# Moving the key-query product stage of the recurrence from the vector engine to GpSimd

A Trainium2 kernel in raw Bass, reviewed for correctness before it was run.

## The reference

~~~python
import numpy as np
import jax
import jax.numpy as jnp
def _softmax(x, axis=-1):
    return jax.nn.softmax(x, axis=axis)
def _gelu(x):
    return jax.nn.gelu(x, approximate=True)
def _silu(x):
    return jax.nn.silu(x)
def _sigmoid(x):
    return jax.nn.sigmoid(x)
def _layernorm(x, axis=-1, eps=1e-05):
    m = jnp.mean(x, axis=axis, keepdims=True)
    v = jnp.var(x, axis=axis, keepdims=True)
    return (x - m) / jnp.sqrt(v + eps)
def _scatter_add(tgt, idx, src, axis=0):
    return tgt.at[idx].add(src)
def _segment_sum(src, seg, n):
    return jax.ops.segment_sum(src, seg, n)
kernel_name = 'mk_prb_d1_jaxref_r8_e60e9e'
def setup_inputs(seed: int=0):
    np.random.seed(seed)
    _w = jnp.asarray
    def _L0_attn_setup():
        import jax, jax.numpy as jnp
        import numpy as np
        from jax import lax
        B, T, D = (2, 128, 256)
        H, DK, DV = (16, 128, 128)
        K_CONV = 4
        def _causal_dwconv(y, w, b):
            yc = y.transpose(0, 2, 1)
            out = lax.conv_general_dilated(yc, w, (1,), [(w.shape[-1] - 1, 0)], feature_group_count=yc.shape[1], dimension_numbers=('NCH', 'OIH', 'NCH'))
            return (out + b[None, :, None]).transpose(0, 2, 1)
        def _recurrence(q, k, v, a, beta):
            def step(S, xs):
                q_t, k_t, v_t, a_t, b_t = xs
                Sk = jnp.einsum('bhvk,bhk->bhv', S, k_t)
                S = a_t[..., None] * S - (b_t[..., None] * (Sk - v_t))[..., None] * k_t[:, :, None, :]
                o_t = jnp.einsum('bhvk,bhk->bhv', S, q_t)
                return (S, o_t)
            tfirst = lambda u: jnp.moveaxis(u, 1, 0)
            S0 = jnp.zeros((q.shape[0], q.shape[2], v.shape[3], q.shape[3]), q.dtype)
            _, o = lax.scan(step, S0, (tfirst(q), tfirst(k), tfirst(v), tfirst(a), tfirst(beta)))
            return jnp.moveaxis(o, 0, 1)
        def _forward(x, Wq, Wk, Wv, Wa, ba, Wb, bb, conv_q_w, conv_q_b, conv_k_w, conv_k_b, conv_v_w, conv_v_b, Wg, ln_g, ln_b, Wo):
            B_, T_, _ = x.shape
            q = jax.nn.silu(_causal_dwconv(x @ Wq.T, conv_q_w, conv_q_b))
            k = jax.nn.silu(_causal_dwconv(x @ Wk.T, conv_k_w, conv_k_b))
            v = jax.nn.silu(_causal_dwconv(x @ Wv.T, conv_v_w, conv_v_b))
            q = q.reshape(B_, T_, H, DK)
            k = k.reshape(B_, T_, H, DK) * DK ** (-0.5)
            v = v.reshape(B_, T_, H, DV)
            a = jax.nn.sigmoid(x @ Wa.T + ba).reshape(B_, T_, H, DV)
            beta = jax.nn.sigmoid(x @ Wb.T + bb)
            o = _recurrence(q, k, v, a, beta)
            mu = o.mean(-1, keepdims=True)
            var = ((o - mu) ** 2).mean(-1, keepdims=True)
            o = (o - mu) * lax.rsqrt(var + 1e-05) * ln_g + ln_b
            g = jax.nn.sigmoid(x @ Wg.T).reshape(B_, T_, H, DV)
            o = (o * g).reshape(B_, T_, H * DV)
            return o @ Wo.T
        key = jax.random.key(seed)
        ks = jax.random.split(key, 12)
        s = 0.02
        w = lambda k, shape: jax.random.normal(k, shape, jnp.float32) * s
        return {'x': jax.random.normal(ks[0], (B, T, D), jnp.float32), 'Wq': w(ks[1], (H * DK, D)), 'Wk': w(ks[2], (H * DK, D)), 'Wv': w(ks[3], (H * DV, D)), 'Wa': w(ks[4], (H * DV, D)), 'ba': jnp.zeros((H * DV,), jnp.float32), 'Wb': w(ks[5], (H, D)), 'bb': jnp.zeros((H,), jnp.float32), 'conv_q_w': w(ks[6], (H * DK, 1, K_CONV)), 'conv_q_b': jnp.zeros((H * DK,), jnp.float32), 'conv_k_w': w(ks[7], (H * DK, 1, K_CONV)), 'conv_k_b': jnp.zeros((H * DK,), jnp.float32), 'conv_v_w': w(ks[8], (H * DV, 1, K_CONV)), 'conv_v_b': jnp.zeros((H * DV,), jnp.float32), 'Wg': w(ks[9], (H * DV, D)), 'ln_g': jnp.ones((DV,), jnp.float32), 'ln_b': jnp.zeros((DV,), jnp.float32), 'Wo': w(ks[10], (D, H * DV))}
    _L0_attn_in = _L0_attn_setup()
    def _L0_ffn_setup():
        import jax, jax.numpy as jnp
        import numpy as np
        B, L, D = (2, 128, 256)
        E, TOP_K, RANK, DFF = (8, 2, 8, 688)
        def _lora(x, A, Bm, scale):
            return x @ A @ Bm * scale
        def _expert_lora(x, A, Bm, w, scale):
            xA = jnp.einsum('bld,edr->bler', x, A)
            xAB = jnp.einsum('bler,erd->bled', xA, Bm) * scale
            return (xAB * w).sum(axis=2)
        key = jax.random.key(seed)
        ks = jax.random.split(key, 18)
        r = lambda k, s, sc: jax.random.normal(k, s, dtype=jnp.float32) * sc
        inv_d = 1.0 / np.sqrt(D)
        inv_f = 1.0 / np.sqrt(DFF)
        return {'x': r(ks[0], (B, L, D), 1.0), 'W_router': r(ks[1], (D, E), inv_d), 'W_gate': r(ks[2], (D, DFF), inv_d), 'W_up': r(ks[3], (D, DFF), inv_d), 'W_down': r(ks[4], (DFF, D), inv_f), 'sA_gate': r(ks[5], (D, RANK), inv_d), 'sB_gate': r(ks[6], (RANK, DFF), 0.02), 'sA_up': r(ks[7], (D, RANK), inv_d), 'sB_up': r(ks[8], (RANK, DFF), 0.02), 'sA_down': r(ks[9], (DFF, RANK), inv_f), 'sB_down': r(ks[10], (RANK, D), 0.02), 'A_gate': r(ks[11], (E, D, RANK), inv_d), 'B_gate': r(ks[12], (E, RANK, DFF), 0.02), 'A_up': r(ks[13], (E, D, RANK), inv_d), 'B_up': r(ks[14], (E, RANK, DFF), 0.02), 'A_down': r(ks[15], (E, DFF, RANK), inv_f), 'B_down': r(ks[16], (E, RANK, D), 0.02), 'expert_bias': jnp.zeros((E,), dtype=jnp.float32)}
    _L0_ffn_in = _L0_ffn_setup()
    _d = {'L0_attn_x': _L0_attn_in['x'], 'L0_attn_Wq': _L0_attn_in['Wq'], 'L0_attn_Wk': _L0_attn_in['Wk'], 'L0_attn_Wv': _L0_attn_in['Wv'], 'L0_attn_Wa': _L0_attn_in['Wa'], 'L0_attn_ba': _L0_attn_in['ba'], 'L0_attn_Wb': _L0_attn_in['Wb'], 'L0_attn_bb': _L0_attn_in['bb'], 'L0_attn_conv_q_w': _L0_attn_in['conv_q_w'], 'L0_attn_conv_q_b': _L0_attn_in['conv_q_b'], 'L0_attn_conv_k_w': _L0_attn_in['conv_k_w'], 'L0_attn_conv_k_b': _L0_attn_in['conv_k_b'], 'L0_attn_conv_v_w': _L0_attn_in['conv_v_w'], 'L0_attn_conv_v_b': _L0_attn_in['conv_v_b'], 'L0_attn_Wg': _L0_attn_in['Wg'], 'L0_attn_ln_g': _L0_attn_in['ln_g'], 'L0_attn_ln_b': _L0_attn_in['ln_b'], 'L0_attn_Wo': _L0_attn_in['Wo'], 'L0_ffn_W_router': _L0_ffn_in['W_router'], 'L0_ffn_W_gate': _L0_ffn_in['W_gate'], 'L0_ffn_W_up': _L0_ffn_in['W_up'], 'L0_ffn_W_down': _L0_ffn_in['W_down'], 'L0_ffn_sA_gate': _L0_ffn_in['sA_gate'], 'L0_ffn_sB_gate': _L0_ffn_in['sB_gate'], 'L0_ffn_sA_up': _L0_ffn_in['sA_up'], 'L0_ffn_sB_up': _L0_ffn_in['sB_up'], 'L0_ffn_sA_down': _L0_ffn_in['sA_down'], 'L0_ffn_sB_down': _L0_ffn_in['sB_down'], 'L0_ffn_A_gate': _L0_ffn_in['A_gate'], 'L0_ffn_B_gate': _L0_ffn_in['B_gate'], 'L0_ffn_A_up': _L0_ffn_in['A_up'], 'L0_ffn_B_up': _L0_ffn_in['B_up'], 'L0_ffn_A_down': _L0_ffn_in['A_down'], 'L0_ffn_B_down': _L0_ffn_in['B_down'], 'L0_ffn_expert_bias': _L0_ffn_in['expert_bias']}
    _x0 = _d['L0_attn_x']
    _d['L0_attn_x'] = jax.random.normal(jax.random.fold_in(jax.random.key(seed), 1), (4, 512, 256), dtype=_x0.dtype)
    del _x0
    return _d
def reference(L0_attn_x, L0_attn_Wq, L0_attn_Wk, L0_attn_Wv, L0_attn_Wa, L0_attn_ba, L0_attn_Wb, L0_attn_bb, L0_attn_conv_q_w, L0_attn_conv_q_b, L0_attn_conv_k_w, L0_attn_conv_k_b, L0_attn_conv_v_w, L0_attn_conv_v_b, L0_attn_Wg, L0_attn_ln_g, L0_attn_ln_b, L0_attn_Wo, L0_ffn_W_router, L0_ffn_W_gate, L0_ffn_W_up, L0_ffn_W_down, L0_ffn_sA_gate, L0_ffn_sB_gate, L0_ffn_sA_up, L0_ffn_sB_up, L0_ffn_sA_down, L0_ffn_sB_down, L0_ffn_A_gate, L0_ffn_B_gate, L0_ffn_A_up, L0_ffn_B_up, L0_ffn_A_down, L0_ffn_B_down, L0_ffn_expert_bias):
    def _L0_attn_ref(x, Wq, Wk, Wv, Wa, ba, Wb, bb, conv_q_w, conv_q_b, conv_k_w, conv_k_b, conv_v_w, conv_v_b, Wg, ln_g, ln_b, Wo):
        import jax, jax.numpy as jnp
        import numpy as np
        from jax import lax
        B, T, D = (2, 128, 256)
        H, DK, DV = (16, 128, 128)
        K_CONV = 4
        def _causal_dwconv(y, w, b):
            yc = y.transpose(0, 2, 1)
            out = lax.conv_general_dilated(yc, w, (1,), [(w.shape[-1] - 1, 0)], feature_group_count=yc.shape[1], dimension_numbers=('NCH', 'OIH', 'NCH'))
            return (out + b[None, :, None]).transpose(0, 2, 1)
        def _recurrence(q, k, v, a, beta):
            def step(S, xs):
                q_t, k_t, v_t, a_t, b_t = xs
                Sk = jnp.einsum('bhvk,bhk->bhv', S, k_t)
                S = a_t[..., None] * S - (b_t[..., None] * (Sk - v_t))[..., None] * k_t[:, :, None, :]
                o_t = jnp.einsum('bhvk,bhk->bhv', S, q_t)
                return (S, o_t)
            tfirst = lambda u: jnp.moveaxis(u, 1, 0)
            S0 = jnp.zeros((q.shape[0], q.shape[2], v.shape[3], q.shape[3]), q.dtype)
            _, o = lax.scan(step, S0, (tfirst(q), tfirst(k), tfirst(v), tfirst(a), tfirst(beta)))
            return jnp.moveaxis(o, 0, 1)
        def _forward(x, Wq, Wk, Wv, Wa, ba, Wb, bb, conv_q_w, conv_q_b, conv_k_w, conv_k_b, conv_v_w, conv_v_b, Wg, ln_g, ln_b, Wo):
            B_, T_, _ = x.shape
            q = jax.nn.silu(_causal_dwconv(x @ Wq.T, conv_q_w, conv_q_b))
            k = jax.nn.silu(_causal_dwconv(x @ Wk.T, conv_k_w, conv_k_b))
            v = jax.nn.silu(_causal_dwconv(x @ Wv.T, conv_v_w, conv_v_b))
            q = q.reshape(B_, T_, H, DK)
            k = k.reshape(B_, T_, H, DK) * DK ** (-0.5)
            v = v.reshape(B_, T_, H, DV)
            a = jax.nn.sigmoid(x @ Wa.T + ba).reshape(B_, T_, H, DV)
            beta = jax.nn.sigmoid(x @ Wb.T + bb)
            o = _recurrence(q, k, v, a, beta)
            mu = o.mean(-1, keepdims=True)
            var = ((o - mu) ** 2).mean(-1, keepdims=True)
            o = (o - mu) * lax.rsqrt(var + 1e-05) * ln_g + ln_b
            g = jax.nn.sigmoid(x @ Wg.T).reshape(B_, T_, H, DV)
            o = (o * g).reshape(B_, T_, H * DV)
            return o @ Wo.T
        return _forward(x, Wq, Wk, Wv, Wa, ba, Wb, bb, conv_q_w, conv_q_b, conv_k_w, conv_k_b, conv_v_w, conv_v_b, Wg, ln_g, ln_b, Wo)
    def _L0_ffn_ref(x, W_router, W_gate, W_up, W_down, sA_gate, sB_gate, sA_up, sB_up, sA_down, sB_down, A_gate, B_gate, A_up, B_up, A_down, B_down, expert_bias):
        import jax, jax.numpy as jnp
        import numpy as np
        B, L, D = (2, 128, 256)
        E, TOP_K, RANK, DFF = (8, 2, 8, 688)
        def _lora(x, A, Bm, scale):
            return x @ A @ Bm * scale
        def _expert_lora(x, A, Bm, w, scale):
            xA = jnp.einsum('bld,edr->bler', x, A)
            xAB = jnp.einsum('bler,erd->bled', xA, Bm) * scale
            return (xAB * w).sum(axis=2)
        scale = 1.0 / RANK
        logits = x @ W_router
        scores = jax.nn.sigmoid(logits)
        biased = scores + expert_bias
        _, topk_idx = jax.lax.top_k(biased, TOP_K)
        topk_scores = jnp.take_along_axis(scores, topk_idx, axis=-1)
        topk_w = topk_scores / (topk_scores.sum(-1, keepdims=True) + 1e-08)
        one_hot = jax.nn.one_hot(topk_idx, E, dtype=x.dtype)
        expert_weights = (one_hot * topk_w[..., None]).sum(axis=2)
        w = expert_weights[..., None]
        gate = x @ W_gate + _lora(x, sA_gate, sB_gate, scale) + _expert_lora(x, A_gate, B_gate, w, scale)
        up = x @ W_up + _lora(x, sA_up, sB_up, scale) + _expert_lora(x, A_up, B_up, w, scale)
        hidden = jax.nn.silu(gate) * up
        out = hidden @ W_down + _lora(hidden, sA_down, sB_down, scale) + _expert_lora(hidden, A_down, B_down, w, scale)
        return out
    x = L0_attn_x
    xn = _layernorm(x, axis=-1)
    x = x + _L0_attn_ref(xn, L0_attn_Wq, L0_attn_Wk, L0_attn_Wv, L0_attn_Wa, L0_attn_ba, L0_attn_Wb, L0_attn_bb, L0_attn_conv_q_w, L0_attn_conv_q_b, L0_attn_conv_k_w, L0_attn_conv_k_b, L0_attn_conv_v_w, L0_attn_conv_v_b, L0_attn_Wg, L0_attn_ln_g, L0_attn_ln_b, L0_attn_Wo) + _L0_ffn_ref(xn, L0_ffn_W_router, L0_ffn_W_gate, L0_ffn_W_up, L0_ffn_W_down, L0_ffn_sA_gate, L0_ffn_sB_gate, L0_ffn_sA_up, L0_ffn_sB_up, L0_ffn_sA_down, L0_ffn_sB_down, L0_ffn_A_gate, L0_ffn_B_gate, L0_ffn_A_up, L0_ffn_B_up, L0_ffn_A_down, L0_ffn_B_down, L0_ffn_expert_bias)
    return x
_drawn_inputs = setup_inputs
def setup_inputs(seed=0):
    import zlib
    import numpy as np
    out = dict(_drawn_inputs(seed))
    spreads = {'L0_attn_ba': (0.0, 0.8),
     'L0_attn_bb': (0.0, 0.8),
     'L0_attn_conv_q_b': (0.0, 0.513),
     'L0_attn_conv_k_b': (0.0, 0.509),
     'L0_attn_conv_v_b': (0.0, 0.509),
     'L0_attn_ln_g': (1.0, 0.6),
     'L0_attn_ln_b': (0.0, 0.1),
     'L0_ffn_expert_bias': (0.0, 0.8)}
    factors = {'L0_attn_Wq': 8.0,
     'L0_attn_Wk': 8.0,
     'L0_attn_Wv': 8.0,
     'L0_attn_Wa': 8.0,
     'L0_attn_Wb': 8.0,
     'L0_attn_conv_q_w': 8.0,
     'L0_attn_conv_k_w': 8.0,
     'L0_attn_conv_v_w': 8.0,
     'L0_attn_Wg': 8.0,
     'L0_ffn_W_router': 8.0,
     'L0_ffn_sA_gate': 8.0,
     'L0_ffn_sB_gate': 8.0,
     'L0_ffn_sA_up': 8.0,
     'L0_ffn_sB_up': 8.0,
     'L0_ffn_sA_down': 8.0,
     'L0_ffn_sB_down': 8.0,
     'L0_ffn_A_gate': 8.0,
     'L0_ffn_B_gate': 8.0,
     'L0_ffn_A_up': 8.0,
     'L0_ffn_B_up': 8.0,
     'L0_ffn_A_down': 8.0,
     'L0_ffn_B_down': 8.0}
    for name, (base, spread) in spreads.items():
        noise = np.random.default_rng([zlib.crc32(name.encode()), seed]).standard_normal(out[name].shape)
        drawn = base * np.exp(spread * noise) if base else spread * noise
        out[name] = jnp.asarray(drawn.astype(out[name].dtype))
    for name, factor in factors.items():
        out[name] = (out[name] * factor).astype(out[name].dtype)
    return out
~~~

## The kernel before

This version passed the check below.

Parts that the change does not touch are left out, as marked.

~~~python
from contextlib import ExitStack
import concourse.bass as bass
from concourse import mybir
F32 = mybir.dt.float32
ALU = mybir.AluOpType
ACT = mybir.ActivationFunctionType
AX = mybir.AxisListType
B, T, D, H, DH = 4, 512, 256, 16, 128
NP = B * H
NT = B * T
KC = 4
E, R, DFF = 8, 8, 688
C = 16
BL = 4
NB = C // BL
NSUP = T // C
HALO = (KC - 1) * B
NI = 2 * C
LR = E * R + R
NF = (DFF + 127) // 128
FW = (DFF + NF - 1) // NF
FT = [min(FW, DFF - FW * f) for f in range(NF)]
NX = NT // 128
CH = 512
NCH = NT // CH
OFF = [0, 7, 12, 15]
K_SCALE = float(DH) ** -0.5
HALF = NP // 2
PC = 256
NPC = NT // PC
PT_ = PC // B
PSC = PT_ // C
OSC = CH // B // C
# ... lines 34 to 40 left out
NSMALL = WR0 + 2 * E
PIECES = []
# ... lines 43 to 46 left out
NPIECE = [len(x) for x in PIECES]
NXP = 4
NWK = 2 * sum(NPIECE) + 1 + NXP
WK0 = [2 * sum(NPIECE[:m]) for m in range(NB)]
NR = 16
SLOTS = [list(range(0, 5)), list(range(5, 10)), list(range(10, 14)), list(range(14, 18))]
ADD_AT = [[(0, 0), (1, 0), (1, 1), (2, 1), (3, 2)], [(0, 1), (1, 1), (2, 0), (2, 1), (3, 2)],
          [(0, 1), (1, 1), (2, 1), (3, 2)], [(0, 1), (1, 1), (2, 1), (3, 2)]]
NQ = 3 * H // 4
JOBS, FIRST, EXTRA = [], [], []
# ... lines 57 to 62 left out
NJ = len(JOBS)
WSLOT = {"q": 0, "k": 1, "v": 2, "a": 3}
TAPS = KC - 1
def build(nc, x_tm, wqT, wkT, wvT, waT, wgT, woT, small, w_gate, w_up, w_down, a_gate, b_gate,
          a_up, b_up, a_down, b_down, out):
    def dram(name, shape):
        return nc.dram_tensor(name, shape, F32, kind="Internal").ap()
# ... lines 70 to 75 left out
    with ExitStack() as ctx:
        def sb(name, shape):
            return ctx.enter_context(nc.sbuf_tensor(name, shape, F32))
        def sem(name):
            return ctx.enter_context(nc.semaphore(name))
        XNT = sb("XNT", [128, 2, HALO + NT])
        SM = sb("SM", [128, NSMALL])
# ... lines 83 to 89 left out
        NARENA = 48256
        arena = sb("arena", [128, NARENA])
        CW = SM[:, CW0:CW0 + 3 * KC * H].rearrange("p (x i h) -> p x i h", x=3, i=KC)
        CB = SM[:, CB0:CB0 + 3 * H].rearrange("p (x h) -> p x h", x=3)
        BA = SM[:, BA0:BA0 + H]
        BB = SM[:, BB0:BB0 + H]
        LNG, LNB = SM[:, LN0:LN0 + 1], SM[:, LN0 + 1:LN0 + 2]
        WB = SM[:, WB0:WB0 + 2 * H].rearrange("p (c h) -> p c h", c=2)
        EB = SM[:, EB0:EB0 + E]
        WR = SM[:, WR0:WR0 + 2 * E].rearrange("p (c e) -> p c e", c=2)
# ... lines 100 to 106 left out
        KQST = take(PSC * NI * NP)
        KRST = take(PSC * C * NP)
        BVST = take(PSC * C * NP)
        AST = take(PSC * C * NP)
        BETA = take(PSC * C * NP)
        PRE = take(2 * 4 * (HALO + PC)).rearrange("p (s h n) -> p s h n", s=2, h=4)
        ACC = take(3 * 4 * PC).rearrange("p (s h n) -> p s h n", s=3, h=4)
        SIG = take(2 * 4 * PC).rearrange("p (s h n) -> p s h n", s=2, h=4)
# ... lines 115 to 118 left out
        S = take(NP * DH).rearrange("v (p k) -> v p k", p=NP)
        Sr = S.rearrange("v (u a r e) k -> v u r a e k", u=4, a=2, r=4)
        Xf = [take(NI * NP)]
        PTZ = take(4 * 8 * DH).rearrange("r (g s v) -> r g s v", g=4, s=8)
# ... lines 123 to 132 left out
        STR = take(2 * 4 * DH).rearrange("k (s a e v) -> k s a e v", s=2, a=2, e=2)
        Xf.append(take(NI * NP))
        KTBf.insert(0, take(2048))
        X = [x.rearrange("v (i p) -> v i p", p=NP) for x in Xf]
        KTB = [x.rearrange("r (s e k) -> r s e k", s=8, e=2) for x in KTBf]
        KQ = [x.rearrange("k (i p) -> k i p", p=NP) for x in KQf]
        KR = [x.rearrange("k (a t p) -> k a t p", a=2, p=HALF) for x in KRf]
        BV = [x.rearrange("v (t p) -> v t p", p=NP) for x in BVf]
        A = [x.rearrange("v (t p) -> v t p", p=NP) for x in Af]
        W = take(C * NP).rearrange("v (a t p) -> v a t p", a=2, p=HALF)
        PR = take(16 * NP).rearrange("k (i p) -> k i p", p=NP)
        GBD = take(2 * 24 * HALF).rearrange("r (a i p) -> r a i p", a=2, i=24)
# ... lines 145 to 147 left out
        PP = PPf.rearrange("v (p t) -> v p t", t=C)
        WHT = PPf[:, 0:256]
        TT = PPf[:, 256:256 + 7 * NP].rearrange("v (a i p) -> v a i p", a=2, i=7)
        KP = take(C * NP).rearrange("k (p t) -> k p t", t=C)
        PTf = take(8 * DH)
        PT = PTf.rearrange("r (s v) -> r s v", s=8)
        OT = take(C * NP)
        SFX = [take(NB * 3 * NP).rearrange("v (m j p) -> v m j p", m=NB, j=3) for _ in range(2)]
        ABL = [take(NB * NP).rearrange("v (m p) -> v m p", m=NB) for _ in range(2)]
        ASF = [take(NB * NP).rearrange("v (m p) -> v m p", m=NB) for _ in range(2)]
        ACH = [take(NP) for _ in range(2)]
        WGT = take(2 * H * DH).rearrange("p (c n) -> p c n", c=2)
        wgt_at = pos[0] - 2 * H * DH
        pos[0] = 0
        WO = take(H * D).rearrange("p (h d) -> p h d", h=H)
        OC = take(OSC * C * NP)
        GATE = take(H * CH).rearrange("p (h n) -> p h n", h=H)
        BASEC = take(4 * D).rearrange("p (q d) -> p q d", q=4)
        SQO = take(2 * CH).rearrange("p (s n) -> p s n", s=2)
        STD = take(2 * CH).rearrange("p (s n) -> p s n", s=2)
        RSTD = take(2 * CH).rearrange("p (s n) -> p s n", s=2)
        NRM = take(2 * CH).rearrange("p (s n) -> p s n", s=2)
        AFF = take(2 * CH).rearrange("p (s n) -> p s n", s=2)
        Z = take(2 * CH).rearrange("p (s n) -> p s n", s=2)
        YT = take(2 * CH).rearrange("p (c n) -> p c n", c=2)
# ... lines 173 to 175 left out
        XIN = take(NX * D).rearrange("p (n d) -> p n d", n=NX)
        XNf = take(NX * D)
        XN = XNf.rearrange("p (n d) -> p n d", n=NX)
        GT = XNf[:, 0:NX * 64].rearrange("p (n a b) -> p n a b", n=NX, a=E)
        EQ = XNf[:, 1024:1024 + NX * 64].rearrange("p (n a b) -> p n a b", n=NX, a=E)
        WEXP = XNf[:, 2048:2048 + NX * LR].rearrange("p (n l) -> p n l", n=NX)
        HID = XNf[:, 0:NF * CH].rearrange("p (f t) -> p f t", f=NF)
        WG = take(2 * DFF).rearrange("p (c f) -> p c f", c=2)
        WU = take(2 * DFF).rearrange("p (c f) -> p c f", c=2)
        WD = take(NF * D).rearrange("p (f d) -> p f d", f=NF)
        BG = take(DFF)
        BU = take(DFF)
        AD = take(NF * LR).rearrange("p (f l) -> p f l", f=NF)
        AG = take(2 * LR).rearrange("p (c l) -> p c l", c=2)
        AU = take(2 * LR).rearrange("p (c l) -> p c l", c=2)
        BD = take(D)
        WT = take(NT)
        XAG = take(CH)
        XAU = take(CH)
        SG = take(2 * CH).rearrange("p (s t) -> p s t", s=2)
        SQ = SG.rearrange("p s t -> p (s t)")
        HAD = take(CH)
        BASE = take(2 * D).rearrange("p (s d) -> p s d", s=2)
        ST8 = take(8 * NX).rearrange("p (k n) -> p k n", k=8)
        SC = take(NX * E).rearrange("p (n e) -> p n e", n=NX)
        BI = take(NX * E).rearrange("p (n e) -> p n e", n=NX)
        RK = take(NX * E).rearrange("p (n e) -> p n e", n=NX)
        tri = take(E * E).rearrange("p (e f) -> p e f", e=E)
        PS = ctx.enter_context(nc.psum_tensor("PS", [128, 8 * 512], F32))
# ... lines 205 to 221 left out
        kq_stored, kr_stored, bv_stored, a_stored = sem("kq_stored"), sem("kr_stored"), sem("bv_stored"), sem("a_stored")
        in_ready = [sem(f"in_ready{i}") for i in range(2)]
        zeros, sfx = sem("zeros"), sem("suffix_products")
        up_psum, s_updated, s_scaled = sem("up_psum"), sem("s_updated"), sem("s_scaled")
        st_psum, st_ready, ro_psum, x_ready = sem("st_psum"), sem("st_ready"), sem("ro_psum"), sem("x_ready")
        prod_ready, bcast_psum = sem("prod_ready"), sem("bcast_psum")
        wk_full, wk_free = sem("work_full"), sem("work_free")
        w_ready, x_decayed, wg_ready, x_step = sem("w_ready"), sem("x_decayed"), sem("wg_ready"), sem("x_step")
# ... lines 230 to 242 left out
        def _(sp):
# ... lines 244 to 260 left out
            for stored in base_stored + [kq_stored, kr_stored, bv_stored, a_stored, o_stored]:
                sp.sem_inc(stored, 16)
            with sp.Fori(0, NCH) as c:
                for q in range(4):
                    sp.wait_ge(base_ready, c * 4 + q + 1)
                    sp.dma_start(base_d[bass.ds(c * CH + 128 * q, 128), :], BASE[:, q % 2, :]).then_inc(base_stored[q % 2], 16)
            def store_chunk(c, which):
                for dst, tile, staged, count, stored in (
# ... lines 269 to 273 left out
                    sp.dma_start(dst[bass.ds(c * PSC, PSC)].rearrange("s k x -> k s x"),
                                 tile.rearrange("k (s x) -> k s x", s=PSC)).then_inc(stored, 16)
            with sp.Fori(0, NPC - 1) as c:
                store_chunk(c, slice(0, 4))
            store_chunk(NPC - 1, slice(0, 2))
            def load(n, c):
                for dst, src in ((KQf, kq_d), (KRf, kr_d), (BVf, bv_d), (Af, a_d)):
                    s = src[n] if isinstance(n, int) else src[bass.ds(n, 1)].rearrange("s k x -> k (s x)")
                    sp.dma_start(dst[c], s).then_inc(in_ready[c], 16)
            def store_outputs(n):
                sp.wait_ge(o_ready, n + 2)
# ... lines 285 to 295 left out
            sp.dma_start(WGT, wgT.rearrange("(c p) n -> p c n", p=128)).then_inc(ld_last, 16)
            with sp.Fori(0, NSUP // 2 - 1) as i:
                for c in range(2):
                    n = i * 2 + c
                    sp.wait_ge(x_step, n * C + C)
                    load(n + 2, c)
                    store_outputs(n)
            sp.wait_ge(x_step, (NSUP - 1) * C)
            load(0, 0)
            for c in range(2):
                sp.wait_ge(o_ready, NSUP - 2 + c + 2)
                sp.dma_start(o_d[NSUP - 2 + c], OT).then_inc(o_stored, 16)
            sp.wait_ge(o_stored, 16 * NSUP + 16)
            sp.wait_ge(wk_free, NWK * NSUP)
            sp.wait_ge(wk_full, NWK * NSUP + 2)
            sp.dma_start(WO, woT.rearrange("(h p) d -> p h d", p=128)).then_inc(ld_wo, 16)
            sp.dma_start(OC.rearrange("v (s x) -> v s x", s=OSC), o_d[0:OSC].rearrange("s v x -> v s x")).then_inc(oc_in, 16)
            sp.dma_start(BASEC[:, :, :], base_d[0:CH, :].rearrange("(q p) d -> p q d", p=128)).then_inc(base_in, 16)
            with sp.Fori(0, NCH - 1) as c:
                sp.wait_ge(cen_psum, c * H + H)
                sp.dma_start(OC.rearrange("v (s x) -> v s x", s=OSC), o_d[bass.ds(c * OSC + OSC, OSC)].rearrange("s v x -> v s x")).then_inc(oc_in, 16)
# ... lines 317 to 319 left out
                sp.wait_ge(out_stored, c * 64 + 64)
                sp.dma_start(BASEC[:, :, :], base_d[bass.ds(c * CH + CH, CH), :].rearrange("(q p) d -> p q d", p=128)).then_inc(base_in, 16)
            for q in range(4):
                sp.wait_ge(fin, (NCH - 1) * 4 + q + 2)
                sp.dma_start(out[(NCH - 1) * CH + 128 * q:(NCH - 1) * CH + 128 * (q + 1), :], BASEC[:, q, :]).then_inc(out_stored, 16)
            sp.wait_ge(out_stored, NCH * 64)
        @block.gpsimd
        def _(pool):
            pool.dma_start(SM[:, :], small).then_inc(ld_small, 16)
            nc.gpsimd.memset(ident[:, :], 0.0).then_inc(consts, 1)
            nc.gpsimd.memset(tri[:, :, :], 1.0).then_inc(consts, 1)
            nc.gpsimd.memset(ones[:, :], 1.0).then_inc(consts, 1)
            nc.gpsimd.memset(eps[:, :], 1e-5).then_inc(consts, 1)
            nc.gpsimd.memset(XNT[:, :, 0:HALO], 0.0).then_inc(consts, 1)
            pool.wait_ge(consts, 5)
            nc.gpsimd.affine_select(out=ident[:, :], in_=ident[:, :], compare_op=ALU.not_equal, fill=1.0,
                                    base=0, pattern=[[-1, 128]], channel_multiplier=1).then_inc(consts, 1)
            nc.gpsimd.affine_select(out=tri[:, :, :], in_=tri[:, :, :], compare_op=ALU.is_gt, fill=0.0,
                                    base=0, pattern=[[1, E], [-1, E]], channel_multiplier=0).then_inc(consts, 1)
            pool.wait_ge(job_full, NPC * NJ)
            nc.gpsimd.memset(S[:, :, :], 0.0).then_inc(zeros, 1)
        @block.scalar
        def _(act):
            act.wait_ge(consts, 4)
            for c in range(4):
                act.wait_ge(ln_var, c + 1)
                nc.scalar.activation(ST8[:, 2, 4 * c:4 * c + 4], ST8[:, 1, 4 * c:4 * c + 4], ACT.Sqrt,
                                     bias=eps[:, 0:1], scale=1.0 / D).then_inc(ln_std, 1)
                if c > 0:
                    for k in range(2):
                        act.wait_ge(xnT_psum, 2 * (c - 1) + k + 1)
                        nc.scalar.copy(XNT[:, k, HALO + CH * (c - 1):HALO + CH * c], bank(2 * (c - 1) + k)).then_inc(xnT_ready, 1)
            for k in range(2):
                act.wait_ge(xnT_psum, 6 + k + 1)
                nc.scalar.copy(XNT[:, k, HALO + CH * 3:HALO + CH * 4], bank(6 + k)).then_inc(xnT_ready, 1)
            act.wait_ge(logits, 1)
            nc.scalar.activation(SC[:, :, :], bank(0, 128).rearrange("p (n e) -> p n e", n=NX), ACT.Sigmoid).then_inc(scores, 1)
            for i in range(4):
                act.wait_ge(wT_psum, i + 1)
                nc.scalar.copy(WT[0:LR, CH * i:CH * (i + 1)], bank(1 + i)[0:LR, :]).then_inc(wT_ready, 1)
            with act.Fori(0, NCH) as c:
                for f in range(NF):
                    act.wait_ge(gu_psum, c * NF + f + 1)
# ... lines 363 to 367 left out
            for _ in range(8):
                nc.scalar.nop().then_inc(job_free, 1)
            with act.Fori(0, NPC) as c:
                def job(g):
                    kind, h0, nh = JOBS[g]
                    act.wait_ge(job_full, c * NJ + g + 1)
                    bk = bank(g % 8)
                    if kind in "ab":
                        dst, bias = (BETA, BB) if kind == "b" else (AST, BA)
                        for k in range(nh):
                            ins = nc.scalar.activation(by_head(dst, h0 + k)[:, 0], bk[:, PC * k:PC * (k + 1)].rearrange("p (t b) -> p t b", b=B),
                                                       ACT.Sigmoid, bias=bias[:, h0 + k:h0 + k + 1])
                        ins.then_inc(job_free, 1)
                    else:
                        x, h = 4 * "qkv".index(kind) + h0 // 4, h0 % 4
                        nc.scalar.copy(PRE[:, x % 2, h, :], bk[:, 0:HALO + PC])
# ... lines 384 to 417 left out
            for _ in range(8):
                nc.scalar.nop().then_inc(ptz_ready, 1)
            with act.Fori(0, NSUP // 2) as i:
                for c in range(2):
                    n = i * 2 + c
# ... lines 423 to 438 left out
                    def decay(k):
                        if k < NR:
# ... lines 441 to 446 left out
                            ins.then_inc(s_scaled, 1)
                    act.wait_ge(in_ready[c], i * 64 + 64)
                    nc.scalar.copy(KP.rearrange("k (a p) t -> k a t p", a=2), KR[c]).then_inc(kp_ready, 1)
                    act.wait_ge(o_ready, n + 1)
                    for m in range(NB):
                        for k in SLOTS[m]:
                            if m < NB - 1 and k == SLOTS[m][-1]:
                                act.wait_ge(wht_psum, n * 3 + m + 1)
                                nc.scalar.copy(WHT, bank(0, 256)).then_inc(wht_ready, 1)
# ... lines 456 to 472 left out
                    nc.scalar.copy(OT.rearrange("v (t p) -> v t p", p=NP), X[c].rearrange("v (t e) p -> v e t p", e=2)[:, 1]).then_inc(o_ready, 1)
            act.wait_ge(o_stored, 16 * NSUP + 16)
            for h in range(H):
                act.wait_ge(gate_psum, h + 1)
# ... lines 477 to 481 left out
            def project_out(c, more):
                for h in range(H + 4 if more else H + 2):
                    if h < H:
                        act.wait_ge(cen_psum, c * H + h + 1)
# ... lines 486 to 506 left out
            for q in range(4):
                gate_sigmoid(q, 4 * q + 4)
            with act.Fori(0, NCH - 1) as c:
                project_out(c, True)
            project_out(NCH - 1, False)
        @block.vector
        def _(dve):
            tt = nc.vector.tensor_tensor
            for c in range(4):
# ... lines 516 to 520 left out
                dve.wait_ge(ln_step, 5 * c + 2)
                tt(XN[:, cs, :], XIN[:, cs, :], ST8[:, 3, cs].unsqueeze(2).to_broadcast([128, 4, D]), ALU.add).then_inc(ln_step, 1)
                dve.wait_ge(ln_step, 5 * c + 3)
                tt(SQ.rearrange("p (n d) -> p n d", n=4), XN[:, cs, :], XN[:, cs, :], ALU.mult).then_inc(ln_step, 1)
# ... lines 525 to 528 left out
                dve.wait_ge(ln_step, 5 * c + 5)
                tt(XN[:, cs, :], XN[:, cs, :], ST8[:, 4, cs].unsqueeze(2).to_broadcast([128, 4, D]), ALU.mult).then_inc(xn_ready, 1)
            dve.wait_ge(consts, 7)
            nc.vector.tensor_reduce(maskG[:, :], ident[:, :].rearrange("r (j p) -> r p j", p=HALF), AX.X, ALU.add).then_inc(masks, 1)
            nc.vector.tensor_reduce(mask8[:, :], ident[:, :].rearrange("r (p t) -> r p t", p=8), AX.X, ALU.add).then_inc(masks, 1)
            nc.vector.tensor_reduce(mask4[:, :], ident[:, :].rearrange("r (g x) -> r g x", g=4), AX.X, ALU.add).then_inc(masks, 1)
# ... lines 535 to 538 left out
            def link(ins):
                ins.then_inc(rt_step, 1)
                steps[0] += 1
                dve.wait_ge(rt_step, steps[0])
            link(tt(BI[:, :, :], SC[:, :, :], EB.unsqueeze(1).to_broadcast([128, NX, E]), ALU.add))
            other = BI.unsqueeze(2).to_broadcast([128, NX, E, E])
            own = BI.unsqueeze(3).to_broadcast([128, NX, E, E])
            dve.wait_ge(xnT_ready, 8)
            link(tt(GT, other, own, ALU.is_gt))
            link(tt(EQ, other, own, ALU.is_equal))
            link(tt(EQ, EQ, tri[:, :, :].unsqueeze(1).to_broadcast([128, NX, E, E]), ALU.mult))
            link(tt(GT, GT, EQ, ALU.add))
            link(nc.vector.tensor_reduce(RK[:, :, :], GT, AX.X, ALU.add))
# ... lines 552 to 556 left out
            link(nc.vector.tensor_scalar(ST8[:, 6, :], ST8[:, 6, :], 1.0 / R, None, ALU.mult))
            link(tt(RK[:, :, :], RK[:, :, :], ST8[:, 6, :].unsqueeze(2).to_broadcast([128, NX, E]), ALU.mult))
            link(nc.vector.memset(WEXP[:, :, E * R:LR], 1.0 / R))
            link(nc.vector.tensor_copy(WEXP[:, :, 0:E * R].rearrange("p n (e r) -> p n e r", e=E),
                                       RK.unsqueeze(3).to_broadcast([128, NX, E, R])))
            assert steps[0] == 15
            dve.wait_ge(wT_ready, 4)
            nc.vector.nop().then_inc(had_ready, 1)
            with dve.Fori(0, NCH) as c:
                wt = WT[0:LR, bass.ds(c * CH, CH)]
                for k, dst in enumerate((XAG, XAU)):
# ... lines 568 to 581 left out
            for _ in range(3):
                nc.vector.nop().then_inc(silu_done, 1)
            with dve.Fori(0, NPC) as c:
                def conv(x):
                    kind = JOBS[FIRST[x]][0]
# ... lines 587 to 595 left out
                def finish(x):
# ... lines 597 to 604 left out
                    elif kind == "k":
                        nc.vector.scalar_tensor_tensor(acc, sig, K_SCALE, acc, ALU.mult, ALU.mult).then_inc(k_scaled, 1)
                        dve.wait_ge(k_scaled, c * (NQ // 3) + x - NQ // 3 + 1)
                        tt(by_head(KQST, h0, 4, 2, 0), acc_t, by_head(BETA, h0, 4), ALU.mult).then_inc(silu_done, 1)
                    else:
                        tt(acc, acc, sig, ALU.mult).then_inc(v_silu, 1)
                        dve.wait_ge(v_silu, c * (NQ // 3) + x - 2 * NQ // 3 + 1)
                        if x == 2 * NQ // 3:
                            dve.wait_ge(bv_stored, c * 16 + 16)
                        tt(by_head(BVST, h0, 4), acc_t, by_head(BETA, h0, 4), ALU.mult).then_inc(silu_done, 1)
                for x in range(NQ):
                    conv(x)
                    if x > 0:
                        finish(x - 1)
                finish(NQ - 1)
            def decays(base, c):
                A4 = Af[c].rearrange("v (m j p) -> v m j p", m=NB, j=BL)
                nc.vector.tensor_copy(SFX[c][:, :, 2, :], A4[:, :, 3, :]).then_inc(sfx, 1)
                tt(SFX[c][:, :, 1, :], A4[:, :, 2, :], A4[:, :, 3, :], ALU.mult).then_inc(sfx, 1)
                dve.wait_ge(sfx, base + 2)
                tt(SFX[c][:, :, 0, :], A4[:, :, 1, :], SFX[c][:, :, 1, :], ALU.mult).then_inc(sfx, 1)
                dve.wait_ge(sfx, base + 3)
                tt(ABL[c], A4[:, :, 0, :], SFX[c][:, :, 0, :], ALU.mult).then_inc(sfx, 1)
                dve.wait_ge(sfx, base + 4)
                nc.vector.tensor_copy(ASF[c][:, 2, :], ABL[c][:, 3, :]).then_inc(sfx, 1)
                tt(ASF[c][:, 1, :], ABL[c][:, 2, :], ABL[c][:, 3, :], ALU.mult).then_inc(sfx, 1)
                dve.wait_ge(sfx, base + 6)
                tt(ASF[c][:, 0, :], ABL[c][:, 1, :], ASF[c][:, 1, :], ALU.mult).then_inc(sfx, 1)
                dve.wait_ge(sfx, base + 7)
                tt(ACH[c], ABL[c][:, 0, :], ASF[c][:, 0, :], ALU.mult).then_inc(sfx, 1)
            def prods(m, j, c):
                t = BL * m + j
                e, hi = 2 * t + 1, 2 * BL * (m + 1)
                tt(PR[:, OFF[j]:OFF[j] + hi - e, :].rearrange("k i (a p) -> k a i p", a=2), KQ[c][:, e:hi, :].rearrange("k i (a p) -> k a i p", a=2),
                   KR[c][:, :, t, :].unsqueeze(2).to_broadcast([128, 2, hi - e, HALF]), ALU.mult).then_inc(prod_ready, 1)
            dve.wait_ge(job_full, NPC * NJ)
            for tile in (PTZ[:, :, :, :], KTBf[1], Xf[0]):
                nc.vector.memset(tile, 0.0).then_inc(zeros, 1)
            dve.wait_ge(bv_stored, 16 * NPC + 16)
            dve.wait_ge(a_stored, 16 * NPC + 16)
            dve.wait_ge(in_ready[0], 64)
            for c in range(2):
                nc.vector.memset(ASF[c][:, NB - 1, :], 1.0).then_inc(zeros, 1)
            dve.wait_ge(zeros, 6)
            decays(0, 0)
            for j in range(BL):
                prods(0, j, 0)
            with dve.Fori(0, NSUP // 2) as i:
                for c in range(2):
                    n = i * 2 + c
                    d = 1 - c
                    Xc = X[c]
                    wk = n * NWK
                    def mask_piece(m, u):
                        if m < NB - 1:
                            half, a, b = PIECES[m][u]
                            k = WK0[m] + u
                            dve.wait_ge(wk_full, wk + k + 1)
                            tt(GBD[:, half, a - 8:b - 8, :], bank(3 + k % 2)[:, 0:HALF * (b - a)].rearrange("r (i p) -> r i p", p=HALF),
                               maskG[:, :].unsqueeze(1).to_broadcast([128, b - a, HALF]), ALU.mult).then_inc(wk_free, 1)
                        else:
                            k = WK0[m] + u
                            dve.wait_ge(wk_full, wk + k + 1)
                            tt(G2.rearrange("r s i e -> r (s i) e"), bank(3 + k % 2).rearrange("r (x e) -> r x e", e=2),
                               maskKT[:, :].unsqueeze(1).to_broadcast([128, 8 * NI, 2]), ALU.mult).then_inc(wk_free, 1)
                    def add_updates(m, at):
                        for k, x in zip(SLOTS[m], ADD_AT[m]):
                            if x == at and k < NR:
                                u, r = divmod(k, 4)
                                dve.wait_ge(up_psum, n * NR + k + 1)
                                sv = Sr[:, u, r].rearrange("v a e k -> v a (e k)")
                                tt(sv, sv, bank(7).rearrange("v (a x) -> v a x", a=2), ALU.add).then_inc(s_updated, 1)
                    for m in range(NB):
                        hi = 2 * BL * (m + 1)
                        for j in range(BL):
                            t = BL * m + j
                            e = 2 * t + 1
                            if j > 0:
                                dve.wait_ge(x_step, n * C + t)
                            tt(W[:, :, t, :], BV[c][:, t, :].rearrange("v (a p) -> v a p", a=2), Xc[:, 2 * t, :].rearrange("v (a p) -> v a p", a=2), ALU.subtract).then_inc(w_ready, 1)
                            tt(Xc[:, e:hi, :], Xc[:, e:hi, :], A[c][:, t, :].unsqueeze(1).to_broadcast([128, hi - e, NP]), ALU.mult).then_inc(x_decayed, 1)
                            for u in range(NPIECE[m] if m < NB - 1 else 1):
                                if (min(u + 1, BL - 1) if m > 0 else u) == j:
                                    mask_piece(m, u)
                            add_updates(m, (j, 0))
                            if j == 0:
                                dve.wait_ge(bcast_psum, n * 8 + 2 * m + 2)
                            dve.wait_ge(w_ready, n * C + t + 1)
                            g = PS[:, 512:1536].rearrange("v (a i p) -> v a i p", a=2, p=HALF)[:, :, OFF[j]:OFF[j] + hi - e, :]
                            wb = W[:, :, t, :].unsqueeze(2).to_broadcast([128, 2, hi - e, HALF])
                            tt(TT[:, :, 0:hi - e, :], g, wb, ALU.mult).then_inc(wg_ready, 1)
                            if m < NB - 1:
                                prods(m + 1, j, c)
                            else:
                                if j == 0:
                                    dve.wait_ge(in_ready[d], (i + 1 + c) * 64)
                                prods(0, j, d)
                            dve.wait_ge(wg_ready, n * C + t + 1)
                            dve.wait_ge(x_decayed, n * C + t + 1)
                            xs = Xc[:, e:hi, :].rearrange("v i (a p) -> v a i p", a=2)
                            tt(xs, xs, TT[:, :, 0:hi - e, :], ALU.add).then_inc(x_step, 1)
                            add_updates(m, (j, 1))
                        wl = W[:, :, BL * m:BL * m + 3, :]
                        tt(wl, wl, SFX[c][:, m, :, :].rearrange("v j (a p) -> v a j p", a=2), ALU.mult).then_inc(what_ready, 1)
                        if m < NB - 1:
                            tt(Xc[:, hi:NI, :], Xc[:, hi:NI, :], ABL[c][:, m, :].unsqueeze(1).to_broadcast([128, NI - hi, NP]), ALU.mult).then_inc(x_blk, 1)
                            add_updates(m, (BL - 1, 2))
                            dve.wait_ge(x_blk, n * 3 + m + 1)
                            for u, (half, a, b) in enumerate(PIECES[m]):
                                k = WK0[m] + NPIECE[m] + u
                                dve.wait_ge(wk_full, wk + k + 1)
                                xs = Xc[:, a:b, HALF * half:HALF * (half + 1)]
                                tt(xs, xs, bank(3 + k % 2)[:, 0:HALF * (b - a)].rearrange("v (i p) -> v i p", p=HALF), ALU.add).then_inc(wk_free, 1)
                            dve.wait_ge(wk_free, wk + WK0[m + 1])
                    dve.wait_ge(what_ready, n * NB + NB)
                    for a in range(2):
                        ps = slice(HALF * a, HALF * (a + 1))
                        tt(PP[:, ps, :].rearrange("v p (m j) -> v m j p", j=BL), W[:, a, :, :].rearrange("v (m j) p -> v m j p", j=BL),
                           ASF[c][:, :, ps].unsqueeze(2).to_broadcast([128, NB, BL, HALF]), ALU.mult).then_inc(p_ready, 1)
                    decays(n * 8 + 8, d)
                    dve.wait_ge(x_ready, n * NR + NR)
                    for g in range(4):
                        dve.wait_ge(wk_full, wk + WK0[NB - 1] + 1 + g + 1)
                        xs = X[d].rearrange("v i (s g e) -> v g s i e", s=8, g=4)[:, g]
                        tt(xs, xs, bank(3 + g).rearrange("v (s i e) -> v s i e", s=8, e=2), ALU.add).then_inc(wk_free, 1)
# ... lines 730 to 732 left out
            nc.vector.tensor_scalar(centre, ident[:, :], -1.0 / DH, None, ALU.add).then_inc(centre_ready, 1)
            with dve.Fori(0, NCH) as c:
                for h in range(H + 1):
                    if h < H:
# ... lines 737 to 753 left out
        def _(pe):
# ... lines 755 to 774 left out
            pe.wait_ge(wT_ready, 4)
            with pe.Fori(0, NCH) as c:
                xs = [XNT[:, k, bass.ds(c * CH + HALO, CH)] for k in range(2)]
                for j, a in enumerate((AG, AU)):
# ... lines 779 to 807 left out
            pe.wait_ge(ld_attn, 16 * 4)
            with pe.Fori(0, NPC) as c:
                for g, (kind, h0, nh) in enumerate(JOBS):
                    pe.wait_ge(job_free, c * NJ + g + 1)
                    cols = HALO + PC if kind in "qkv" else PC
                    for k in range(nh):
                        for kt in range(2):
                            if kind == "b":
                                w = WB[:, kt, h0 + k:h0 + k + 1].to_broadcast([128, 128])
                            else:
                                w = W4[:, WSLOT[kind], kt, DH * (h0 + k):DH * (h0 + k + 1)]
                            ins = mm(bank(g % 8)[:, cols * k:cols * (k + 1)], w,
                                     XNT[:, kt, bass.ds(c * PC + (HALO + PC - cols), cols)], start=(kt == 0), stop=(kt == 1))
                    ins.then_inc(job_full, 1)
            def broadcast_products(prod_count):
                pe.wait_ge(prod_ready, prod_count)
                for a in range(2):
                    mm(bank(1 + a).rearrange("v (i p) -> v i p", p=HALF), ones[:, :], PR[:, :, HALF * a:HALF * (a + 1)], start=True, stop=True).then_inc(bcast_psum, 1)
            def key_products(m, u, c):
                half, a, b = PIECES[m][u]
                k = WK0[m] + u
                mm(bank(3 + k % 2)[:, 0:HALF * (b - a)].rearrange("r (i p) -> r i p", p=HALF), KR[c][:, half, BL * m:BL * (m + 1), :].rearrange("k t p -> k (t p)"),
                   KQ[c][:, a:b, HALF * half:HALF * (half + 1)], start=True, stop=True).then_inc(wk_full, 1)
            pe.wait_ge(in_ready[0], 64)
            pe.wait_ge(zeros, 6)
            broadcast_products(BL)
            for u in range(2):
                key_products(0, u, 0)
            with pe.Fori(0, NSUP // 2) as i:
                for c in range(2):
                    n = i * 2 + c
# ... lines 839 to 851 left out
                    def read(k):
                        j = k - 2
                        if 0 <= j < NR:
                            u, r = divmod(j, 4)
                            if j == 0:
                                pe.wait_ge(in_ready[d], (i + 1 + c) * 64)
                            else:
                                pe.wait_ge(x_ready, n * NR + j)
                            pe.wait_ge(st_ready, n * NR + j + 1)
                            for a in range(2):
                                for e in range(2):
                                    q = 2 * a + e
                                    p0 = 16 * u + 8 * a + 4 * (r // 2)
                                    ins = mm(bank(5)[:, 4 * NI * q:4 * NI * (q + 1)].rearrange("v (i p) -> v i p", p=4), STR[:, j % 2, a, e, :],
                                             KQ[d][:, :, p0:p0 + 4], start=True, stop=True)
                            ins.then_inc(ro_psum, 1)
                        j = k - 1
# ... lines 869 to 878 left out
                    def products(m, u):
                        k = WK0[m] + u
                        pe.wait_ge(wk_free, wk + k - 1)
                        if m < NB - 1:
                            key_products(m, u, c)
                        else:
# ... lines 885 to 890 left out
                    for m in range(NB):
                        np_ = NPIECE[m] if m < NB - 1 else 1
                        for x, k in enumerate(SLOTS[m]):
                            update(k)
                            if m < NB - 1 and k == SLOTS[m][-1]:
                                if m > 0:
                                    pe.wait_ge(kt_ready, n * 2 + m)
                                pe.wait_ge(what_ready, n * NB + m + 1)
                                for a in range(2):
                                    ins = nc.tensor.transpose(bank(0)[:, 128 * a:128 * (a + 1)], W[:, a, BL * m:BL * (m + 1), :].rearrange("v t p -> v (t p)"), ident[:, :])
# ... lines 901 to 905 left out
                        if m < NB - 1:
                            pe.wait_ge(wht_ready, n * 3 + m + 1)
                            for u, (half, a, b) in enumerate(PIECES[m]):
                                k = WK0[m] + NPIECE[m] + u
                                pe.wait_ge(wk_free, wk + k - 1)
                                mm(bank(3 + k % 2)[:, 0:HALF * (b - a)].rearrange("r (i p) -> r i p", p=HALF), WHT[:, 128 * half:128 * (half + 1)], GBD[:, half, a - 8:b - 8, :],
                                   start=True, stop=True).then_inc(wk_full, 1)
                            pe.wait_ge(wg_ready, n * C + BL * (m + 1))
                            broadcast_products(n * C + BL * (m + 2))
                            if m < 2:
# ... lines 916 to 942 left out
            pe.wait_ge(ld_last, 16)
            pe.wait_ge(wk_free, NWK * NSUP)
            pe.wait_ge(pt_ready, 2 * NSUP)
            def gate(h, xs, b):
                for kt in range(2):
# ... lines 948 to 991 left out
def kernel(**inputs):
# ... lines 993 to 1026 left out
    args = [nc.dram_tensor(k, v.shape, mybir.dt.from_np(v.dtype), kind="ExternalInput").ap() for k, v in arrays.items()]
    args.append(nc.dram_tensor("out", (NT, D), F32, kind="ExternalOutput").ap())
# ... lines 1029 to 1033 left out
~~~

## The change

The elementwise products of `KQ` and `KR` that fill `PR`, the operand of the ones-matmul broadcast, are taken off the busy vector queue and run on the idle GpSimd engine. GpSimd produces the four products of the first block ahead of the loop. In each block it then waits until `PR` has been consumed (`bcast_psum`) and computes the four products of the next block, waiting on `in_ready[d]` where that block belongs to the next super-step. The vector engine keeps the serial X updates and picks up the broadcast from PSUM as before.

~~~diff
--- before.py
+++ after.py
@@ -337,8 +337,29 @@
             nc.gpsimd.affine_select(out=tri[:, :, :], in_=tri[:, :, :], compare_op=ALU.is_gt, fill=0.0,
                                     base=0, pattern=[[1, E], [-1, E]], channel_multiplier=0).then_inc(consts, 1)
             pool.wait_ge(job_full, NPC * NJ)
             nc.gpsimd.memset(S[:, :, :], 0.0).then_inc(zeros, 1)
+            def prods(m, j, c):
+                t = BL * m + j
+                e, hi = 2 * t + 1, 2 * BL * (m + 1)
+                nc.gpsimd.tensor_tensor(PR[:, OFF[j]:OFF[j] + hi - e, :].rearrange("k i (a p) -> k a i p", a=2), KQ[c][:, e:hi, :].rearrange("k i (a p) -> k a i p", a=2),
+                                        KR[c][:, :, t, :].unsqueeze(2).to_broadcast([128, 2, hi - e, HALF]), ALU.mult).then_inc(prod_ready, 1)
+            pool.wait_ge(in_ready[0], 64)
+            for j in range(BL):
+                prods(0, j, 0)
+            with pool.Fori(0, NSUP // 2) as i:
+                for c in range(2):
+                    n = i * 2 + c
+                    d = 1 - c
+                    for m in range(NB):
+                        pool.wait_ge(bcast_psum, n * 8 + 2 * m + 2)
+                        if m == NB - 1:
+                            pool.wait_ge(in_ready[d], (i + 1 + c) * 64)
+                        for j in range(BL):
+                            if m < NB - 1:
+                                prods(m + 1, j, c)
+                            else:
+                                prods(0, j, d)
         @block.scalar
         def _(act):
             act.wait_ge(consts, 4)
             for c in range(4):
@@ -631,13 +652,8 @@
                 dve.wait_ge(sfx, base + 6)
                 tt(ASF[c][:, 0, :], ABL[c][:, 1, :], ASF[c][:, 1, :], ALU.mult).then_inc(sfx, 1)
                 dve.wait_ge(sfx, base + 7)
                 tt(ACH[c], ABL[c][:, 0, :], ASF[c][:, 0, :], ALU.mult).then_inc(sfx, 1)
-            def prods(m, j, c):
-                t = BL * m + j
-                e, hi = 2 * t + 1, 2 * BL * (m + 1)
-                tt(PR[:, OFF[j]:OFF[j] + hi - e, :].rearrange("k i (a p) -> k a i p", a=2), KQ[c][:, e:hi, :].rearrange("k i (a p) -> k a i p", a=2),
-                   KR[c][:, :, t, :].unsqueeze(2).to_broadcast([128, 2, hi - e, HALF]), ALU.mult).then_inc(prod_ready, 1)
             dve.wait_ge(job_full, NPC * NJ)
             for tile in (PTZ[:, :, :, :], KTBf[1], Xf[0]):
                 nc.vector.memset(tile, 0.0).then_inc(zeros, 1)
             dve.wait_ge(bv_stored, 16 * NPC + 16)
@@ -646,10 +662,8 @@
             for c in range(2):
                 nc.vector.memset(ASF[c][:, NB - 1, :], 1.0).then_inc(zeros, 1)
             dve.wait_ge(zeros, 6)
             decays(0, 0)
-            for j in range(BL):
-                prods(0, j, 0)
             with dve.Fori(0, NSUP // 2) as i:
                 for c in range(2):
                     n = i * 2 + c
                     d = 1 - c
@@ -692,14 +706,8 @@
                             dve.wait_ge(w_ready, n * C + t + 1)
                             g = PS[:, 512:1536].rearrange("v (a i p) -> v a i p", a=2, p=HALF)[:, :, OFF[j]:OFF[j] + hi - e, :]
                             wb = W[:, :, t, :].unsqueeze(2).to_broadcast([128, 2, hi - e, HALF])
                             tt(TT[:, :, 0:hi - e, :], g, wb, ALU.mult).then_inc(wg_ready, 1)
-                            if m < NB - 1:
-                                prods(m + 1, j, c)
-                            else:
-                                if j == 0:
-                                    dve.wait_ge(in_ready[d], (i + 1 + c) * 64)
-                                prods(0, j, d)
                             dve.wait_ge(wg_ready, n * C + t + 1)
                             dve.wait_ge(x_decayed, n * C + t + 1)
                             xs = Xc[:, e:hi, :].rearrange("v i (a p) -> v a i p", a=2)
                             tt(xs, xs, TT[:, :, 0:hi - e, :], ALU.add).then_inc(x_step, 1)
~~~

## The check

The check is the build for the chip, then a run in the instruction-level simulator with its race detector on. The run must end, and the outputs must be finite and agree with the reference within bounds. The ways it can end:

A. it passes
B. a data race: two accesses to the same memory (SBUF, PSUM or DRAM) that nothing orders, a PSUM bank conflict among them
C. a semaphore race: a wait that different increments can meet, or an increment or clear that is not ordered with a wait and can change what the wait sees
D. deadlock or hang: instructions wait on each other for ever, whether the build finds the cycle, the simulator stops, or the run times out
E. NaN or inf turns up in an output or on the way
F. wrong values: finite, but they differ from the reference by more than the check allows
G. a read of memory that was never written or still holds another tile's data, or an access out of bounds
H. the build refuses the kernel: no space, an operand or instruction that the hardware rules do not allow, or a check of the builder such as low-precision accumulation
I. the chip stops the program with an error

## The review, before the run

**`PR` in the steady loop.** GpSimd writes it and PE reads it in `broadcast_products`.
- The row counts are 7, 5, 3, 1 at `OFF` 0, 7, 12, 15, which fills 16 rows.
- `prod_ready` is 4 after the prologue and n*16 + 4(m+2) after block (n, m). That matches `broadcast_products(n * C + BL * (m + 2))`.
- `bcast_psum` is 2 after the prologue and n*8 + 2m + 2 once block (n, m) is broadcast. `pool.wait_ge(bcast_psum, n * 8 + 2 * m + 2)` therefore protects the overwrite. Safe.

**`KQ`/`KR` reuse.** `load(n + 2, c)` waits for `x_step` n*16+16. The last GpSimd reads of slot c are `prods(3, j, c)`. They lead to `prod_ready`, then PE, then `bcast_psum` n*8+8, which DVE awaits at m=3, j=0 before the last four `x_step` increments. Safe. The `in_ready[d]` targets are (i+1)*64 for d=1 and (i+2)*64 for d=0; each load adds 4*16. Correct, and the final `load(0, 0)` feeds the last trip.

**The `in_ready[d]` wait that DVE lost.** `decays(n * 8 + 8, d)` reads `Af[d]` and comes before the `x_ready` wait. PE waits for `in_ready[d]` in `read(2)`, in block 0. DVE waits for `up_psum` of updates 3 and 4 in the same block through `ADD_AT[0]`. If `read(k)` sits in the slot loop, as its form implies, the order survives transitively.

**Broadcast banks 1 and 2.** PE still has `pe.wait_ge(wg_ready, n * C + BL * (m + 1))` for m<3. The m=3 tail is not shown and is presumably the same. No wait cycle appears: products need the previous broadcast, and the next broadcast needs products and `wg_ready`.

**Operands.** fp32 `tensor_tensor` in SBUF on GpSimd, with a partition and three free dims and no PSUM operand. Legal, with the same arithmetic.

**Prologue: the place that deserves the least trust.** On DVE the first `prods(0, j, 0)` came after `bv_stored >= 16*NPC+16`, `a_stored >= 16*NPC+16`, `in_ready[0] >= 64` and `zeros >= 6`. On GpSimd it comes after only `job_full` and `in_ready[0]`. `PR` lives in the shared arena, so the overlay matters.

The convolution phase takes `KQST` 8192, `KRST`, `BVST`, `AST` and `BETA` 4096 each, `PRE` 2144, `ACC` 3072, `SIG` 2048. With 16384 for `W4` the sum is 48224, just under `NARENA`. `S`, `Xf[0]`, `PTZ` and `KTBf[1]` are cleared after `job_full` alone and total exactly 16384, so `W4` must be at the bottom. That puts `BVST` at 28672–32768 and `AST` at 32768–36864.

The recurrence phase runs 16384, then the load buffers (4096+2048+2048+2048) to 26624, `STR` to 27648, `Xf[1]` to 29696, `KTBf[0]` to 31744, `W` to 32768. `PR` is then 32768–33792, inside `AST`. Arena slack allows hidden tiles to shift it by about 1.5K at most, still inside `AST`.

The last chunk of `AST` is written by ACT and read by a store DMA that increments `a_stored`. `job_full` says only that PE filled PSUM, neither that ACT evacuated it nor that the store read it.

`in_ready[0]` would help if SP waited for the last A store before `load(0, 0)`. The split `store_chunk(NPC - 1, slice(0, 2))` before `load` is defined, and DVE's own `bv_stored` and `a_stored` waits, suggest that the load is issued once the KQ and KR staging is free, with BV and A drained independently. GpSimd then writes `PR` over `AST` with nothing ordering it after the store. PE's wait on `zeros >= 6` orders only the reader of `PR`.

A remaining escape is an unshown SP wait on `a_stored` ahead of `load(0, 0)`.

Chances: A 17%, B 74%, C 2%, D 2%, E 1%, F 2%, G 1%, H 1%, I 0%.

Forecast: B

## The result

The version failed with a data race.

~~~text
RaceCondition: Single-core race (core 0)
WRITE(arena) without proper synchronization with prior op READ(arena) that updates a_stored to 144, but this WRITE only waited on a_stored >= 128. The prior op is SDMA packets on HWDGE queue of SP (qSPDynamicHW) engines 0,1,2,3,4,5,6,7,8,9,10,11,12,13,14,15 (#69 on engine 0).
Prior Instruction I-177 :  SP DMACopy wait:S[job_free]>=520 out=[dt.float32@a_d_set+3670016:[[1024, 128], [131072, 4], [1, 1024]]] in=[dt.float32@arena_set+32768:[[48256, 128], [1024, 4], [1, 1024]]] queue=qSPDynamicHW mode=Copy oob_is_err=True cce_op=AluOpType.bypass single_packet=False ant_dge_precooked=True  update:S[a_stored]+=16
Current Instruction I-365 :  PL TensorTensor wait:S[in_ready0]>=64 out=[dt.float32@arena_set+32768:[[48256, 128], [32, 2], [64, 7], [1, 32]]] in=[dt.float32@arena_set+16448:[[48256, 128], [32, 2], [64, 7], [1, 32]], dt.float32@arena_set+20480:[[48256, 128], [512, 2], [0, 7], [1, 32]]] op=AluOpType.mult  update:S[prod_ready]++1
~~~

## The repair

A later version passed the same check. Against the failing version:

~~~diff
--- before.py
+++ after.py
@@ -337,18 +337,20 @@
             nc.gpsimd.affine_select(out=tri[:, :, :], in_=tri[:, :, :], compare_op=ALU.is_gt, fill=0.0,
                                     base=0, pattern=[[1, E], [-1, E]], channel_multiplier=0).then_inc(consts, 1)
             pool.wait_ge(job_full, NPC * NJ)
             nc.gpsimd.memset(S[:, :, :], 0.0).then_inc(zeros, 1)
             def prods(m, j, c):
                 t = BL * m + j
                 e, hi = 2 * t + 1, 2 * BL * (m + 1)
                 nc.gpsimd.tensor_tensor(PR[:, OFF[j]:OFF[j] + hi - e, :].rearrange("k i (a p) -> k a i p", a=2), KQ[c][:, e:hi, :].rearrange("k i (a p) -> k a i p", a=2),
                                         KR[c][:, :, t, :].unsqueeze(2).to_broadcast([128, 2, hi - e, HALF]), ALU.mult).then_inc(prod_ready, 1)
+            pool.wait_ge(bv_stored, 16 * NPC + 16)
+            pool.wait_ge(a_stored, 16 * NPC + 16)
             pool.wait_ge(in_ready[0], 64)
             for j in range(BL):
                 prods(0, j, 0)
             with pool.Fori(0, NSUP // 2) as i:
                 for c in range(2):
                     n = i * 2 + c
                     d = 1 - c
                     for m in range(NB):
                         pool.wait_ge(bcast_psum, n * 8 + 2 * m + 2)
~~~

## Why

**The fault.** Before the change, the first four products ran on the vector queue. They came after these lines in program order:

- `dve.wait_ge(bv_stored, 16 * NPC + 16)`
- `dve.wait_ge(a_stored, 16 * NPC + 16)`
- `dve.wait_ge(in_ready[0], 64)`

The change moved `prods(0, j, 0)` to the GpSimd queue. There, apart from the early `pool.wait_ge(consts, 5)`, the only waits ahead of it are `pool.wait_ge(job_full, NPC * NJ)` and `pool.wait_ge(in_ready[0], 64)`. The storage waits stayed on the vector engine, where they no longer order the writer of `PR`.

**Why `a_stored` matters for `PR`.** The arena is laid out more than once over the same columns.

- The tool shows the last A store (I-177) reading columns from 32768, 4 × 1024 of them. That is `AST`, 32768–36864.
- Its DRAM offset is 3670016 = 28 × 131072. With `PSC` = 4, this is chunk 7, the last of `NPC` = 8.
- I-365 writes from the same column 32768, with 7 rows of 64 in two halves. That is `OFF[0]` with `hi - e` = 7, and its wait is `in_ready0>=64`, so it is the first prologue product, j = 0.
- All 16 rows of `PR` take 1024 columns, exactly the first slab of the staged chunk.

**The counts.** `a_stored` starts with 16 from `sp.sem_inc(stored, 16)`. Eight stores bring it to 16 + 8 × 16 = 144. The tool grants the GpSimd write only `a_stored >= 128`, one store short. A per-chunk wait of the form `c * 16 + 16` gives 128 at c = 7. The vector engine has such a line for `bv_stored`; the corresponding wait for `a_stored` is not printed.

`in_ready[0]` does not close the gap. It says the four loads into slot 0 have landed. By the same layout, slot 0 of those buffers lies over `KQST`, so the space they fill does not depend on the last A store.

`pe.wait_ge(zeros, 6)` does follow the vector engine's storage waits, through the `ASF` memsets. It holds PE, which reads `PR`, and not the prologue writes on GpSimd.

The products inside the loop are not exposed. Each waits for `bcast_psum`, and PE's first broadcast comes after `zeros` reaches 6, hence after `a_stored` reached 144.

**The repair.** It adds two lines before the prologue products.

- `pool.wait_ge(a_stored, 16 * NPC + 16)` removes the reported race. 144 is reached only when the last A store has finished reading `AST`. It is a cure: it supplies the missing order and does not merely quiet the detector.
- `pool.wait_ge(bv_stored, 16 * NPC + 16)` restores the other storage wait, but the reported race does not need it. `BVST` is taken directly before `AST` with 4096 columns, so it ends at 32768, where `PR` begins. Whether the `a_stored` line alone passes was not run.

The repaired version did not restore the vector engine's own `in_ready[d]` wait and still passed. The check therefore found no fault in dropping that wait.

**Not settled.** The lines on SP that issue the last A store and `load(0, 0)` are left out, so their order is not shown. The message names one conflict. It does not say whether the scalar engine's writes of `AST` in the last chunk were also unordered, or whether the other three prologue products would have been reported.

## On a chip

It could do harm on a chip: GpSimd could overwrite the first slab of `AST` while the SDMA engines still read it, so `a_d` could hold key products in place of decays for one super-step, with wrong values and no error. This rests on the overlapping columns in the tool message and on the Trainium skill page "DMA: Bandwidth & Descriptors", by which only the full completion increment shows that a transfer is done. Whether the timing would make it happen is not shown.

## The review in hindsight

The forecast was right. The deciding step was to compare the waits ahead of the first `prods(0, j, 0)` on the two engines ("On GpSimd it comes after only `job_full` and `in_ready[0]`") and then to lay the two arena phases over each other.

The sum that put "`PR` is then 32768–33792, inside `AST`" agrees to the column with the tool's `arena_set+32768` for both accesses. It also rejected the two tempting substitutes for good reasons: `in_ready[0]` would help if SP waited for the last A store before `load(0, 0)`, which the printed lines do not show, and `zeros >= 6` "orders only the reader of `PR`".

It rightly kept open an SP wait on `a_stored` ahead of `load(0, 0)`, since those lines are left out. The message shows that no wait to 144 stood in the chain. No real flaw.

## What to carry to other kernels

When work moves from one engine's queue to another, list every wait that stood before it in the old queue, including those placed for other instructions, and find for each what orders the new queue. Where one arena is laid out again for a later phase, compute the column range of each moved write and find who last read or wrote those columns. A store DMA that drains staging is such a reader, and its full completion count shows that the space is free. A wait held by the consumer of a buffer does not by itself protect what lay under the buffer from its producer.
